# A change to a kernel

A Trainium2 kernel in Tile for eight cores. Each change is traced through the code before it is run; then its result is given, and at the end why.

## The inputs

From the reference program:

~~~python
kernel_name = 'mk_sandwich_d1_jaxref_r4_60825c'
~~~

The reference program's inputs, by name, type and shape, before any split over the cores:

~~~text
L0_attn_hidden_states: bfloat16 [4, 1024, 512]
L0_attn_Wq: bfloat16 [2048, 512]
L0_attn_bq: bfloat16 [2048]
L0_attn_Wk: bfloat16 [512, 512]
L0_attn_bk: bfloat16 [512]
L0_attn_Wv: bfloat16 [512, 512]
L0_attn_bv: bfloat16 [512]
L0_attn_Wo: bfloat16 [512, 2048]
L0_ffn_gate_w: bfloat16 [32, 512]
L0_ffn_bias_corr: bfloat16 [32]
L0_ffn_up_w: bfloat16 [32, 256, 512]
L0_ffn_down_w: bfloat16 [32, 512, 256]
L0_ffn_shared_up_w: bfloat16 [1024, 512]
L0_ffn_shared_down_w: bfloat16 [512, 1024]
~~~

## The kernel

This version passes the check below.

~~~python
import contextlib
import numpy as np
import concourse.bass as bass
import concourse.tile as tile
from concourse import mybir
from concourse.libnrt import PhysicalAddress, get_dma_mask_from_physical, logical_to_physical_core_id
F = mybir.dt.float32
B = mybir.dt.bfloat16
U32 = mybir.dt.uint32
A = mybir.AluOpType
AF = mybir.ActivationFunctionType
X = mybir.AxisListType.X
PSUM = bass.MemoryType.PSUM
POOL = mybir.EngineType.Pool
GROUPS = [list(range(8))]
PAD = -(2.0 ** 99)
HIT = -(2.0 ** 100)
def input_shard_spec():
    c8 = ("core_a", "core_b", "hbm")
    return {
        "L0_attn_hidden_states": (("core_a", "core_b"), "hbm", None),
        "L0_attn_Wq": (c8, None),
        "L0_attn_Wk": (c8, None),
        "L0_attn_Wv": (c8, None),
        "L0_attn_Wo": (None, c8),
        "L0_ffn_up_w": (c8, None, None),
        "L0_ffn_down_w": (c8, None, None),
        "L0_ffn_shared_up_w": (c8, None),
        "L0_ffn_shared_down_w": (None, c8),
    }
def _phys(arm, rank):
    return logical_to_physical_core_id(arm.logical - arm.logical % 8 + rank)
def _mask(arm, src, dst):
    return get_dma_mask_from_physical(_phys(arm, src), _phys(arm, dst))
def _send(cc, arm, dst_rank, out_ap, in_ap, sem, **kw):
    pa = PhysicalAddress.from_phys(_phys(arm, dst_rank))
    cc.remote_dma(out_ap, in_ap, remote_sem=sem, pid=pa.pnc, routing_id=pa.rid,
                  dma_engine_mask=_mask(arm, arm.logical % 8, dst_rank), **kw)
def _constants():
    p = np.arange(128)
    e, rt = p // 32, p % 32
    c = {}
    c["ident"] = np.eye(128)
    c["tri"] = (p[:, None] <= p[None, :])
    same = e[:, None] == e[None, :]
    c["pre"] = same & (rt[:, None] < rt[None, :])
    c["inc"] = same & (rt[:, None] <= rt[None, :])
    c["iota"] = np.tile(np.arange(256)[None, :], (128, 1))
    c["row"] = 128 * rt[:, None]
    cb = np.concatenate([np.asarray(v, np.float32) for v in c.values()], 1)
    cols, off = {}, 0
    for k, v in c.items():
        cols[k] = (off, v.shape[1])
        off += v.shape[1]
    f = {}
    f["slot"] = p[:, None] + 128 * np.arange(2)[None, :]
    f["trash"] = 3968.0 + p[:, None] + 128 * (np.arange(8)[None, :] % 2)
    cf = np.concatenate([np.asarray(v, np.float32) for v in f.values()], 1)
    off = 0
    for k, v in f.items():
        cols[k] = (off, v.shape[1])
        off += v.shape[1]
    return cb, cf, cols
def kernel(tc, ins, outs):
    import ml_dtypes
    nc = tc.nc
    V = nc.vector
    i = {k[3:]: v[tuple(slice(None) for _ in v.shape)] for k, v in ins.items()}
    out = outs[0][:, :, :]
    xin = i["attn_hidden_states"]
    cb_, cf_, ccol = _constants()
    ctb = nc.inline_tensor(cb_.astype(ml_dtypes.bfloat16), name="ctb")
    ctf = nc.inline_tensor(cf_, name="ctf")
    xg = nc.dram_tensor("xg", [4096, 512], B)
    dense = nc.dram_tensor("dense", [4096 + 256, 512], B)
    with contextlib.ExitStack() as st:
        sb = st.enter_context(tc.tile_pool(name="sb", bufs=1))
        wk = st.enter_context(tc.tile_pool(name="wk", bufs=2))
        ps = st.enter_context(tc.tile_pool(name="ps", bufs=1, space=PSUM))
        def trp():
            return ps.tile([128, 8, 128], B, name="tr", tag="mm", bufs=4)
        def mmp(shape):
            return ps.tile(shape, F, name="mm", tag="mm", bufs=4)
        def pair(which):
            return ps.tile([128, 2, 512], F, name="pr" + which, tag="pr" + which)
        def after(dma, ins):
            tc.add_manual_dep(dma.ins, ins.ins.name,
                              mybir.DependencyInfo(mybir.DependencyClass.Sync, mybir.DependencyReason.DATA),
                              reason="the send takes the DMA engines first")
        def transpose8(blocks, dst, eng):
            tp = trp()
            for n, b_ in enumerate(blocks):
                nc.tensor.transpose(tp[:, n, :], b_, ident)
            n = len(blocks)
            if eng == "a":
                nc.scalar.copy(dst, tp[:, 0:n, :])
            else:
                V.tensor_copy(dst, tp[:, 0:n, :])
        nc.scalar.preload_act_table_set("natural_log_exp_and_others")
        x = sb.tile([128, 4, 512], B, name="x")
        cst = sb.tile([128, cb_.shape[1]], B, name="cst")
        csf = sb.tile([128, cf_.shape[1]], F, name="csf")
        early = sb.tile([128, 16384], B, name="early", tag="FIN")
        def part_of(o, cnt, pat=None, **kw):
            ap = early[:, o:o + cnt]
            return ap.rearrange(pat, **kw) if pat else ap
        xnT = part_of(0, 2048, "p (a f) -> p a f", a=4)
        wkvn = part_of(2048, 1024, "p (n f) -> p n f", n=2)
        wkvs = part_of(3072, 512)
        wkv = part_of(6144, 4096, "p (r f) -> p r f", r=8)
        wqs = part_of(10240, 1024)
        won = part_of(11264, 1024, "p (a f) -> p a f", a=4)
        sun = part_of(12288, 512)
        sdn = part_of(12800, 512, "p (a f) -> p a f", a=4)
        wqn = part_of(13312, 1024, "p (a f) -> p a f", a=2)
        xT = part_of(14336, 2048, "p (t a f) -> p t a f", t=4, a=4)
        eun = sb.tile([128, 4, 2, 512], B, name="eun", tag="HS")
        edn = sb.tile([128, 4, 4, 256], B, name="edn", tag="YE")
        ld = nc.sync.dma_start
        la = nc.scalar.dma_start
        ld(out=cst[:, 0:128], in_=ctb[:, 0:128])
        for n, name in enumerate(("attn_Wk", "attn_Wv")):
            la(out=wkvn[0:64, n, :], in_=i[name])
        for t in range(4):
            ld(out=x[:, t, :], in_=xin[0, t * 128:(t + 1) * 128, :])
        ld(out=wqn, in_=i["attn_Wq"].rearrange("(h p) c -> p h c", p=128))
        gwn = sb.tile([32, 512], B, name="gwn")
        la(out=gwn[:], in_=i["ffn_gate_w"])
        brow = sb.tile([2, 1024], B, name="brow")
        V.memset(brow[:, 0:512], 1.0)
        bqn = sb.tile([16, 128], B, name="bqn")
        gbr = sb.tile([1, 32], B, name="gbr")
        nc.gpsimd.dma_start(out=brow[0:1, 0:512], in_=i["attn_bk"].unsqueeze(0))
        nc.gpsimd.dma_start(out=brow[0:1, 512:1024], in_=i["attn_bv"].unsqueeze(0))
        ld(out=won, in_=i["attn_Wo"].rearrange("(o p) e -> p o e", p=128))
        ld(out=sun, in_=i["ffn_shared_up_w"])
        ld(out=sdn, in_=i["ffn_shared_down_w"].rearrange("(o p) e -> p o e", p=128))
        nc.gpsimd.dma_start(out=bqn[:], in_=i["attn_bq"].rearrange("(h d) -> h d", d=128))
        nc.gpsimd.dma_start(out=gbr[:], in_=i["ffn_bias_corr"].unsqueeze(0))
        ld(out=cst[:, 128:], in_=ctb[:, 128:])
        ld(out=csf[:], in_=ctf[:])
        zero = sb.tile([128, 544], B, name="zero")
        nc.gpsimd.memset(zero[:], 0.0)
        def C(name):
            o, n = ccol[name]
            return (csf if name in ("slot", "trash") else cst)[:, o:o + n]
        ident = C("ident")
        iota = C("iota")
        ones = sb.tile([128, 128], B, name="ones")
        V.memset(ones[:], 1.0)
        wu = sb.tile([128, 512], B, name="wu")
        V.memset(wu[:], 0.0)
        def const(v, name):
            t_ = sb.tile([128, 1], F, name=name)
            V.memset(t_[:], v)
            return t_
        eps5, eps6, neg1, one = const(1e-5, "eps5"), const(1e-6, "eps6"), const(-1.0, "neg1"), const(1.0, "one")
        def ln_stats(src, name, mv=None):
            s6 = wk.tile([128, 6], F, name=name + "6", tag="s6")
            V.bn_stats(s6[:], src)
            if mv is None:
                mv = wk.tile([128, 2], F, name=name + "mv", tag="mv")[:]
            V.bn_aggr(mv, s6[:])
            rs = wk.tile([128, 1], F, name=name + "rs", tag="rs", bufs=4)
            nc.scalar.activation(rs[:], mv[:, 1:2], AF.Ln, bias=eps5[:])
            nc.scalar.activation(rs[:], rs[:], AF.Exp, scale=-0.5)
            return mv, rs
        st.enter_context(tc.manual_schedule(engines={mybir.EngineType.PE, mybir.EngineType.Activation, mybir.EngineType.DVE, POOL}))
        xn = sb.tile([128, 4, 512], B, name="xn", tag="N")
        mvx = sb.tile([128, 4, 2], F, name="mvx")
        big = sb.tile([128, 16384], B, name="big", tag="BIG")
        sqT = big[:, 0:8192].rearrange("p (h f) -> p h f", h=16)
        wqT = big[:, 8192:16384].rearrange("p (h c f) -> p h c f", h=16, c=4)
        wqd = big[:, 8192:16384].rearrange("p (r f) -> p r f", r=8)
        def xn_turn(t, eng):
            transpose8([xn[:, t, cc * 128:cc * 128 + 128] for cc in range(4)], xnT[:, :, t * 128:t * 128 + 128], eng)
        tp = trp()
        for n in range(2):
            for cc in range(4):
                nc.tensor.transpose(tp[:, n * 4 + cc, 0:64], wkvn[0:64, n, cc * 128:cc * 128 + 128], ident[0:64, 0:64])
        nc.scalar.copy(wkvs.rearrange("p (a f) -> p a f", a=8), tp[:, :, 0:64])
        def warm(n):
            wp = pair("n")
            for _ in range(n):
                nc.tensor.matmul(wp[:, 0, :], lhsT=ones[:], rhs=wu[:], start=True, stop=True)
        warm(4)
        with tc.collective(replica_groups=GROUPS, shared_outs=[wkv], sems=1, stream="wkv") as cc_:
            (s0,) = cc_.sems
            inc = cc_.remote_dma_broadcast_einops(wkv, wkvs, remote_sem=s0, repeat="R p f -> S p R f")
            cc_.wait_inc(s0, inc, acquire=[wkv])
        def ln1(t):
            _, rs = ln_stats(x[:, t, :], f"l1{t}", mvx[:, t, :])
            return lambda: V.tensor_scalar(xn[:, t, :], x[:, t, :], mvx[:, t, 0:1], rs[:], A.subtract, A.mult)
        turn = [ln1(0), ln1(1)]
        turn[0]()
        turn[1]()
        transpose8([wqn[:, h, cc * 128:cc * 128 + 128] for h in range(2) for cc in range(4)],
                   wqs.rearrange("p (h f) -> p h f", f=128), "a")
        with tc.collective(replica_groups=GROUPS, shared_outs=[wqd], sems=1, stream="wq") as cc_:
            (s0,) = cc_.sems
            inc = cc_.remote_dma_broadcast_einops(wqd, wqs, remote_sem=s0, repeat="R p f -> S p R f")
            wq_sent = cc_.last_trigger
            cc_.wait_inc(s0, inc, acquire=[wqd])
        after(ld(out=eun[:], in_=i["ffn_up_w"].rearrange("e (h p) d -> p e h d", p=128)), wq_sent)
        after(ld(out=edn[:], in_=i["ffn_down_w"].rearrange("e (o p) h -> p e o h", p=128)), wq_sent)
        turn = [ln1(2), ln1(3)]
        turn[0]()
        turn[1]()
        xn_turn(0, "a")
        xn_turn(1, "a")
        gwp = trp()
        for cc in range(4):
            nc.tensor.transpose(gwp[:, cc, 0:32], gwn[:, cc * 128:cc * 128 + 128], ident[0:32, 0:32])
        gwT = sb.tile([128, 4, 32], B, name="gwT")
        V.tensor_copy(gwT[:], gwp[:, 0:4, 0:32])
        bvp = mmp([128, 512])
        nc.tensor.matmul(bvp[:], lhsT=ones[0:1, :], rhs=brow[0:1, 512:1024], start=True, stop=True)
        bvb = sb.tile([128, 4, 128], F, name="bvb")
        nc.scalar.copy(bvb[:].rearrange("p g e -> p (g e)"), bvp[:])
        bqp = trp()
        nc.tensor.transpose(bqp[:, 0, 0:16], bqn[:], ident[0:16, 0:16])
        bq = sb.tile([128, 16], F, name="bq")
        bq1 = sb.tile([128, 16], F, name="bq1")
        V.tensor_copy(bq[:], bqp[:, 0, 0:16])
        V.tensor_scalar(bq1[:], bq[:], 1.0, None, A.add)
        warm(2)
        xn_turn(2, "a")
        xn_turn(3, "v")
        wonp = sb.tile([128, 2, 4, 128], B, name="wonp")
        for a in range(2):
            for hh in range(2):
                for c in range(2):
                    nc.gpsimd.tensor_copy(wonp[:, a, :, 64 * c + 32 * hh:64 * c + 32 * hh + 32],
                                          won[:, :, 128 * hh + 64 * a + 32 * c:128 * hh + 64 * a + 32 * c + 32])
        def wkvT(n, cc):
            return wkv[:, :, n * 256 + cc * 64:n * 256 + cc * 64 + 64]
        sk = sb.tile([128, 4, 512], B, name="sk", tag="S")
        vx = sb.tile([128, 4, 4, 129], B, name="vx", tag="T")
        nc.gpsimd.memset(vx[:, :, :, 128:129], 1.0)
        for t in range(4):
            kp = mmp([128, 512])
            for cc in range(4):
                nc.tensor.matmul(kp[:], lhsT=xnT[:, cc, t * 128:t * 128 + 128], rhs=wkvT(0, cc), start=cc == 0, stop=False)
            nc.tensor.matmul(kp[:], lhsT=ones[0:2, :], rhs=brow[:, 0:512], start=False, stop=True)
            ek = wk.tile([128, 512], B, name="ek", tag="em")
            nc.scalar.activation(ek[:], kp[:], AF.Exp, bias=neg1[:])
            V.scalar_tensor_tensor(out=sk[:, t, :], in0=ek[:], scalar=1.0, in1=kp[:], op0=A.min, op1=A.max)
            vp = mmp([128, 512])
            for cc in range(4):
                nc.tensor.matmul(vp[:], lhsT=xnT[:, cc, t * 128:t * 128 + 128], rhs=wkvT(1, cc), start=cc == 0, stop=cc == 3)
            V.tensor_tensor(vx[:, t, :, 0:128], vp[:].rearrange("p (g e) -> p g e", g=4), bvb[:], A.add)
        def woT(h):
            return wst[:, h // 2, (h % 2) * 512:(h % 2) * 512 + 512]
        def wg(h):
            return wst[:, h // 2, 1024 + (h % 2) * 64:1024 + (h % 2) * 64 + 64]
        def suT(hb, cc):
            return sst[:, hb, cc * 128:cc * 128 + 128]
        def sdT(hb):
            return sst[:, hb, 512:1024]
        kv = sb.tile([128, 4, 129], B, name="kv")
        ksb = sb.tile([128, 4, 32], B, name="ksb")
        def qhead(h):
            qp = mmp([128, 512])
            for cc in range(4):
                nc.tensor.matmul(qp[:], lhsT=wqT[:, h, cc, :], rhs=xnT[:, cc, :], start=cc == 0, stop=cc == 3)
            eq = wk.tile([128, 512], B, name="eq", tag="eq", bufs=3)
            nc.scalar.activation(eq[:], qp[:], AF.Exp, bias=bq[:, h:h + 1])
            em = wk.tile([128, 512], B, name="em", tag="em")
            V.tensor_scalar(em[:], eq[:], 1.0, None, A.min)
            V.scalar_tensor_tensor(out=sqT[:, h, :], in0=qp[:], scalar=bq1[:, h:h + 1], in1=em[:], op0=A.add, op1=A.max)
        rr = {}
        def norm(j):
            np_ = pair("n")[:, 0, :]
            for q4 in range(4):
                nc.tensor.matmul(np_[32 * q4:32 * q4 + 32, :], lhsT=ksb[:, j // 2, :], rhs=sqT[:, 2 * j + q4 % 2, :],
                                 start=True, stop=True, tile_position=(0, 32 * q4))
            r = rr[j] = wk.tile([128, 512], F, name="r", tag="r")
            nc.scalar.activation(r[:], np_, AF.Ln, bias=eps6[:])
            nc.scalar.activation(r[:], r[:], AF.Exp, scale=-1.0)
        def attend(j):
            ap_ = pair("a")
            for a in range(2):
                for q4 in range(4):
                    c0 = 64 * a + 32 * (q4 // 2)
                    nc.tensor.matmul(ap_[32 * q4:32 * q4 + 32, a, :], lhsT=kv[:, j // 2, c0:c0 + 32], rhs=sqT[:, 2 * j + q4 % 2, :],
                                     start=True, stop=True, tile_position=(0, 32 * q4))
            V.tensor_tensor(sqT[:, 2 * j:2 * j + 2, :], ap_[:], rr[j][:].unsqueeze(1).broadcast_to([128, 2, 512]), A.mult)
        zps = {}
        def proj(t, heads=range(16)):
            if t not in zps:
                zps[t] = (mmp([128, 512])[:], mmp([128, 64])[:]) if t == 0 else (lambda q: (q[:, 0, :], q[:, 1, 0:64]))(pair("na"[t % 2]))
            z, lz = zps[t]
            for h in heads:
                at = sqT[:, h, t * 128:t * 128 + 128]
                nc.tensor.matmul(z, lhsT=at, rhs=woT(h), start=h == 0, stop=h == 15)
                nc.tensor.matmul(lz, lhsT=at, rhs=wg(h), start=h == 0, stop=h == 15)
        gbg = sb.tile([128, 2, 32], F, name="gbg")
        gb, ngs = gbg[:, 0, :], gbg[:, 1, :]
        lx = sb.tile([128, 4, 32], F, name="lx")
        def gate_terms():
            gbp = mmp([128, 2, 32])
            nc.tensor.matmul(gbp[:, 0, :], lhsT=ones[0:1, :], rhs=gbr[:], start=True, stop=True)
            for cc in range(4):
                nc.tensor.matmul(gbp[:, 1, :], lhsT=ones[:], rhs=gwT[:, cc, :], start=cc == 0, stop=cc == 3)
            V.tensor_copy(gb, gbp[:, 0, :])
            V.tensor_scalar(ngs, gbp[:, 1, :], -1.0, None, A.mult)
            lxp = mmp([128, 4, 32])
            for t in range(4):
                for cc in range(4):
                    nc.tensor.matmul(lxp[:, t, :], lhsT=xT[:, t, cc, :], rhs=gwT[:, cc, :], start=cc == 0, stop=cc == 3)
            V.tensor_copy(lx[:], lxp[:])
        qhead(0)
        qhead(1)
        kvs = sb.tile([128, 516], B, name="kvs")
        for g2 in range(2):
            kvp = mmp([128, 2, 129])
            for gg in range(2):
                g = g2 * 2 + gg
                for t in range(4):
                    nc.tensor.matmul(kvp[:, gg, :], lhsT=sk[:, t, g * 128:g * 128 + 128], rhs=vx[:, t, g, :], start=t == 0, stop=t == 3)
            if g2:
                V.tensor_copy(kvs[:, g2 * 258:g2 * 258 + 258], kvp[:].rearrange("p g e -> p (g e)"))
            else:
                nc.scalar.copy(kvs[:, g2 * 258:g2 * 258 + 258], kvp[:].rearrange("p g e -> p (g e)"))
        kvr = sb.tile([128, 516], B, name="kvr")
        with tc.collective(replica_groups=GROUPS, shared_outs=[kvr[:]], sems=1, stream="kv") as cc_:
            (s0,) = cc_.sems
            for arm in tc.SwitchCoreId([POOL], n=128):
                r_ = arm.logical % 8
                _send(cc_, arm, r_ ^ 1, kvr[:], kvs[:], s0)
                cc_.wait_inc(s0, _mask(arm, r_ ^ 1, r_).bit_count(), acquire=[kvr[:]])
        wst = sb.tile([128, 8, 1152], B, name="wst", tag="WO")
        sst = sb.tile([128, 8, 1024], B, name="sst")
        wos = sb.tile([128, 1152], B, name="wos")
        sos = sb.tile([128, 1024], B, name="sos")
        transpose8([wonp[:, h, ob, :] for h in range(2) for ob in range(4)],
                   wos[:, 0:1024].rearrange("p (h f) -> p h f", f=128), "v")
        transpose8([sun[:, cc * 128:cc * 128 + 128] for cc in range(4)] + [sdn[:, ob, :] for ob in range(4)],
                   sos[:].rearrange("p (h f) -> p h f", f=128), "a")
        wgp = mmp([128, 2, 32])
        for h in range(2):
            for ob in range(4):
                nc.tensor.matmul(wgp[:, h, :], lhsT=wonp[:, h, ob, :], rhs=gwT[:, ob, :], start=ob == 0, stop=ob == 3)
        wgo = wos[:, 1024:1152].rearrange("p (h a f) -> p h a f", h=2, a=2)
        V.tensor_copy(wgo[:, :, 0, :], wgp[:])
        V.tensor_tensor(wgo[:, :, 1, :], wgp[:], wgo[:, :, 0, :], A.subtract)
        with tc.collective(replica_groups=GROUPS, shared_outs=[wst[:]], sems=1, stream="wo") as cc_:
            (s0,) = cc_.sems
            inc = cc_.remote_dma_broadcast_einops(wst[:], wos[:], remote_sem=s0, repeat="R p f -> S p R f")
            cc_.wait_inc(s0, inc, acquire=[wst[:]])
        with tc.collective(replica_groups=GROUPS, shared_outs=[sst[:]], sems=1, stream="sh") as cc_:
            (s0,) = cc_.sems
            inc = cc_.remote_dma_broadcast_einops(sst[:], sos[:], remote_sem=s0, repeat="R p f -> S p R f")
            wo_sent = cc_.last_trigger
            cc_.wait_inc(s0, inc, acquire=[sst[:]])
        dflat = dense[:, :].rearrange("(a b) c -> a (b c)", b=34).rearrange("a (n f) -> a n f", n=32)
        for n in range(4):
            after(ld(out=dflat[:, 8 * n:8 * n + 8, :], in_=zero[:].unsqueeze(1).broadcast_to([128, 8, 544])), wo_sent)
        for j in range(8):
            if j == 1:
                V.tensor_tensor(kv[:].rearrange("p g e -> p (g e)"), kvs[:], kvr[:], A.add)
                V.tensor_copy(ksb[:], kv[:, :, 128:129].broadcast_to([128, 4, 32]))
            if j > 0:
                qhead(2 * j)
                qhead(2 * j + 1)
            if j > 1:
                attend(j - 2)
            if j > 0:
                norm(j - 1)
        for t in (0, 2):
            transpose8([x[:, t + k, cc * 128:cc * 128 + 128] for k in range(2) for cc in range(4)],
                       xT[:, t:t + 2].rearrange("p t a f -> p (t a) f"), "a")
        proj(0, range(0, 4))
        attend(6)
        norm(7)
        gate_terms()
        proj(0, range(4, 10))
        attend(7)
        proj(0, range(10, 14))
        x1 = sb.tile([128, 4, 512], F, name="x1")
        x1n = sb.tile([128, 4, 512], B, name="x1n", tag="S")
        x1T = sb.tile([128, 4, 512], B, name="x1T", tag="T")
        mall = sb.tile([128, 32, 4], B, name="mall")
        wall = sb.tile([128, 32, 4], B, name="wall")
        gsp = sb.tile([128, 4, 12], F, name="gsp")
        mkp = sb.tile([128, 4, 36], F, name="mkp")
        m8 = sb.tile([128, 2, 4, 8], F, name="m8")
        nc.gpsimd.memset(gsp[:], PAD)
        nc.gpsimd.memset(mkp[:], PAD)
        nc.gpsimd.memset(mkp[:, :, 32:33], HIT)
        scp = sb.tile([128, 4, 33], F, name="scp")
        nc.gpsimd.memset(scp[:, :, 32:33], 1e-20)
        cs = sb.tile([128, 4], F, name="cs")
        xgp = xg[:, :].rearrange("(r t p) c -> t r p c", r=8, t=4)
        def norms(t):
            zp, lz = zps[t]
            u = x1[:, t, :]
            s6 = wk.tile([128, 6], F, name=f"s6{t}", tag="s6")
            V.bn_stats(s6[:], zp)
            yield
            mv = wk.tile([128, 2], F, name=f"mv{t}", tag="mva")
            V.bn_aggr(mv[:], s6[:])
            rs = wk.tile([128, 1], F, name=f"rsa{t}", tag="rsa")
            nc.scalar.activation(rs[:], mv[:, 1:2], AF.Ln, bias=eps5[:])
            nc.scalar.activation(rs[:], rs[:], AF.Exp, scale=-0.5)
            yield
            V.scalar_tensor_tensor(out=u, in0=zp, scalar=rs[:], in1=x[:, t, :], op0=A.mult, op1=A.add)
            V.tensor_tensor(cs[:, t:t + 1], mv[:, 0:1], rs[:], A.mult)
            yield
            nmu = wk.tile([128, 1], F, name="nmu", tag="nmu")
            V.scalar_tensor_tensor(out=nmu[:], in0=cs[:, t:t + 1], scalar=-1.0, in1=mvx[:, t, 0:1], op0=A.mult, op1=A.subtract)
            sq = wk.tile([128, 512], B, name="sq", tag="eq", bufs=3)
            rs2 = wk.tile([128, 1], F, name=f"rsb{t}", tag="rsb")
            nc.scalar.activation(sq[:], u, AF.Square, bias=nmu[:], accum_out=rs2[:])
            nc.scalar.activation(rs2[:], rs2[:], AF.Ln, scale=1.0 / 512, bias=eps5[:])
            nc.scalar.activation(rs2[:], rs2[:], AF.Exp, scale=-0.5)
            lg = wk.tile([128, 32], F, name="lg", tag="lg")
            V.scalar_tensor_tensor(out=lg[:], in0=lz[:, 0:32], scalar=rs[:], in1=lx[:, t, :], op0=A.mult, op1=A.add)
            yield
            V.scalar_tensor_tensor(out=lg[:], in0=lz[:, 32:64], scalar=rs[:], in1=lg[:], op0=A.mult, op1=A.add)
            yield
            V.scalar_tensor_tensor(out=lg[:], in0=ngs, scalar=nmu[:], in1=lg[:], op0=A.mult, op1=A.subtract)
            sc = scp[:, t, 0:32]
            nc.scalar.activation(sc, lg[:], AF.Exp, scale=rs2[:])
            nc.scalar.activation(sc, sc, AF.Ln, bias=one[:])
            nc.scalar.activation(sc, sc, AF.Exp, scale=-1.0)
            yield
            nr = wk.tile([128, 1], F, name="nr", tag="nr")
            V.tensor_tensor(nr[:], nmu[:], rs2[:], A.mult)
            nc.scalar.activation(x1n[:, t, :], u, AF.Identity, scale=rs2[:], bias=nr[:])
            yield
        def route(t0):
            tt = slice(t0, t0 + 2)
            sc = scp[:, tt, 0:32]
            scc = wk.tile([128, 2, 32], F, name="scc", tag="scc")
            V.tensor_tensor(scc[:], sc, gb.unsqueeze(1).broadcast_to([128, 2, 32]), A.add)
            yield
            v4 = scc[:].rearrange("p t (g k) -> p (t g) k", k=4)
            mx = wk.tile([128, 16, 2], F, name="mx", tag="mx")
            sm = wk.tile([128, 16, 2], F, name="sm", tag="sm")
            V.tensor_tensor(mx[:], v4[:, :, 0:2], v4[:, :, 2:4], A.max)
            V.tensor_tensor(sm[:], v4[:, :, 0:2], v4[:, :, 2:4], A.add)
            yield
            ga = wk.tile([128, 16], F, name="ga", tag="ga")
            gm = wk.tile([128, 16], F, name="gm", tag="gm")
            V.tensor_tensor(ga[:], mx[:, :, 0], mx[:, :, 1], A.add)
            V.tensor_tensor(gm[:], sm[:, :, 0], sm[:, :, 1], A.max)
            yield
            V.tensor_tensor(gsp[:, tt, 0:8], ga[:].rearrange("p (t g) -> p t g", g=8), gm[:].rearrange("p (t g) -> p t g", g=8), A.max)
            yield
            for t in (t0, t0 + 1):
                V.max(m8[:, 0, t, :], gsp[:, t, :])
            yield
            V.memset(m8[:, 0, tt, 4:8], PAD)
            yield
            gr = wk.tile([128, 2, 12], F, name="gr", tag="gr")
            for t in (t0, t0 + 1):
                V.match_replace(gr[:, t - t0, :], m8[:, 0, t, :], gsp[:, t, :], HIT)
            yield
            for t in (t0, t0 + 1):
                V.scalar_tensor_tensor(out=mkp[:, t, 0:32].rearrange("p (g k) -> p g k", k=4),
                                       in0=gr[:, t - t0, 0:8].unsqueeze(2).broadcast_to([128, 8, 4]), scalar=HIT,
                                       in1=v4[:, 8 * (t - t0):8 * (t - t0) + 8], op0=A.is_equal, op1=A.mult)
            yield
            for t in (t0, t0 + 1):
                V.max(m8[:, 1, t, :], mkp[:, t, :])
            yield
            V.memset(m8[:, 1, tt, 4:8], PAD)
            yield
            mr = wk.tile([128, 2, 36], F, name="mr", tag="mr")
            for t in (t0, t0 + 1):
                V.match_replace(mr[:, t - t0, :], m8[:, 1, t, :], mkp[:, t, :], HIT)
            yield
            w = wk.tile([128, 2, 33], F, name="w", tag="w")
            ss = wk.tile([128, 2, 2], F, name="ss", tag="ss")
            for t in (t0, t0 + 1):
                V.scalar_tensor_tensor(out=w[:, t - t0, :], in0=mr[:, t - t0, 0:33], scalar=HIT, in1=scp[:, t, :],
                                       op0=A.is_equal, op1=A.mult, accum_out=ss[:, t - t0, 0:1])
            V.tensor_scalar(mall[:, :, tt], mr[:, :, 0:32].rearrange("p t e -> p e t"), HIT, None, A.is_equal)
            yield
            V.reciprocal(ss[:, :, 1], ss[:, :, 0])
            yield
            V.scalar_tensor_tensor(out=wall[:, :, tt].rearrange("p e t -> p t e"), in0=w[:, :, 0:32], scalar=2.5,
                                   in1=ss[:, :, 1:2].broadcast_to([128, 2, 32]), op0=A.mult, op1=A.mult)
            yield
        def together(*gens):
            gens = list(gens)
            while gens:
                for g in list(gens):
                    if next(g, gens) is gens:
                        gens.remove(g)
        def zipped(first, second):
            for _ in first:
                next(second, None)
        def spread(cc_, a):
            inc = cc_.remote_dma_broadcast_einops(xgp[a], x1n[:, a, :], remote_sem=cc_.sems[a], repeat="R p f -> S R p f", exact_deps=True)
            cc_.wait_inc(cc_.sems[a], inc, acquire=[xgp[a]])
        euT = sb.tile([128, 4, 2, 4, 128], B, name="euT")
        edT = sb.tile([128, 4, 2, 512], B, name="edT")
        xx = sb.tile([128, 8192], B, name="xx", tag="WO")
        xe = xx[:, 0:4096].rearrange("p (s f) -> p s f", s=8)
        xeT = xx[:, 4096:8192].rearrange("p (e c f) -> p e c f", e=4, c=4)
        hs = sb.tile([128, 8, 512], B, name="hs")
        def blocks(n, bank=None):
            e = n // 2
            tp = ps.tile([128, 8, 128], B, name="tr" + bank, tag="pr" + bank) if bank else trp()
            if n % 2 == 0:
                src = [eun[:, e, hb, cc * 128:cc * 128 + 128] for hb in range(2) for cc in range(4)]
                dst = euT[:, e, :, :, :].rearrange("p h c f -> p (h c) f")
            else:
                src = [edn[:, e, ob, hb * 128:hb * 128 + 128] for hb in range(2) for ob in range(4)]
                dst = edT[:, e, :, :].rearrange("p h (o f) -> p (h o) f", f=128)
            for k, b_ in enumerate(src):
                nc.tensor.transpose(tp[:, k, :], b_, ident)
            return lambda: nc.scalar.copy(dst, tp[:])
        def x1_turn(t, k):
            tp = trp()
            for c8 in range(4 * k):
                nc.tensor.transpose(tp[:, c8, :], x1n[:, t + c8 // 4, c8 % 4 * 128:c8 % 4 * 128 + 128], ident)
            return lambda: nc.scalar.copy(x1T[:, :, t * 128:(t + k) * 128].rearrange("p c (t f) -> p t c f", t=k),
                                          tp[:, 0:4 * k, :].rearrange("p (t c) f -> p t c f", t=k))
        def squared_relu(dst, h, half=False):
            rl = wk.tile([128, 256 if half else 512], B, name="rl", tag="em")
            nc.scalar.activation(rl[:], h, AF.Relu)
            V.scalar_tensor_tensor(out=dst, in0=h, scalar=0.0, in1=rl[:], op0=A.max, op1=A.mult)
        def share_up(hb, on_act=False, between=None):
            up = mmp([128, 512])
            for cc in range(4):
                if cc == 2 and between:
                    between()
                nc.tensor.matmul(up[:], lhsT=suT(hb, cc), rhs=x1T[:, cc, :], start=cc == 0, stop=cc == 3)
            def done():
                if on_act:
                    rl = wk.tile([128, 512], F, name="rl2", tag="r")
                    nc.scalar.activation(rl[:], up[:], AF.Relu)
                    nc.scalar.activation(hs[:, hb, :], rl[:], AF.Square)
                else:
                    squared_relu(hs[:, hb, :], up[:])
            return done
        with tc.collective(replica_groups=GROUPS, shared_outs=[xg[:, :]], sems=4, stream="xg") as cc_:
            proj(0, range(14, 16))
            proj(1)
            together(norms(0))
            spread(cc_, 0)
            proj(2)
            together(norms(1))
            spread(cc_, 1)
            r01 = route(0)
            proj(3)
            zipped(norms(2), r01)
            spread(cc_, 2)
            cp_ = [blocks(0)]
            early_turns = [x1_turn(0, 2), x1_turn(2, 1)]
            cp_.append(blocks(1))
            for k, _ in enumerate(norms(3)):
                next(r01, None)
                if k == 1:
                    for done in early_turns:
                        done()
            spread(cc_, 3)
            x1_turn(3, 1)()
        cp_ += [blocks(2, "n"), blocks(3, "a")]
        r23 = route(2)
        for done in cp_:
            done()
        together(r01, r23)
        cwp = mmp([128, 2, 128])
        nc.tensor.matmul(cwp[:, 0, :], lhsT=mall[:].rearrange("p e t -> p (e t)"), rhs=C("tri"), start=True, stop=True)
        nc.tensor.matmul(cwp[:, 1, :], lhsT=wall[:].rearrange("p e t -> p (e t)"), rhs=ident, start=True, stop=True)
        cw = sb.tile([128, 2, 128], B, name="cw")
        V.tensor_copy(cw[:], cwp[:])
        win = sb.tile([128, 2, 128], B, name="win")
        with tc.collective(replica_groups=GROUPS, shared_outs=[win[:]], sems=1, stream="wt") as cc_:
            (s0,) = cc_.sems
            inc = cc_.remote_dma_broadcast_einops(win[:].rearrange("p a f -> p (a f)"), cw[:].rearrange("p a f -> p (a f)"), remote_sem=s0,
                                                  rearrange="R (S e t) f -> S (e R t) f", sizes=dict(e=4, t=4))
            cc_.wait_inc(s0, inc, acquire=[win[:]])
        sup = share_up(0, True)
        cin, wsl = win[:, 0, :], win[:, 1, :]
        cpp = mmp([128, 2])
        nc.tensor.matmul(cpp[:, 0:1], lhsT=C("pre"), rhs=cin[:, 127:128], start=True, stop=True)
        nc.tensor.matmul(cpp[:, 1:2], lhsT=C("inc"), rhs=cin[:, 127:128], start=True, stop=True)
        cpi = sb.tile([128, 2], F, name="cpi")
        V.tensor_copy(cpi[:], cpp[:])
        oa = sb.tile([128, 256], B, name="oa")
        oh = sb.tile([128, 256], B, name="oh")
        cpb = sb.tile([128, 128], B, name="cpb")
        nc.scalar.activation(cpb[:], ones[:], AF.Copy, scale=cpi[:, 0:1])
        V.tensor_scalar(oa[:], iota, cpi[:, 1:2], None, A.is_ge)
        V.scalar_tensor_tensor(out=oh[:], in0=iota, scalar=cpi[:, 0:1], in1=oa[:], op0=A.is_ge, op1=A.subtract)
        sup()
        blocks(4, "n")()
        il = sb.tile([128, 8], F, name="il")
        gidx = sb.tile([128, 8], U32, name="gidx")
        def ohs(s):
            e, hf = s // 2, s % 2
            return oh[32 * e:32 * e + 32, hf * 128:hf * 128 + 128], slice(32 * e, 32 * e + 32)
        part = sb.tile([128, 4, 8, 512], B, name="part", tag="BIG")
        dv = dense[0:4096, :].rearrange("(s t p) c -> t s p c", s=8, t=4)
        fin = early[:].rearrange("p (r f) -> p r f", r=8)
        rs_block = contextlib.ExitStack()
        rs = rs_block.enter_context(tc.collective(replica_groups=GROUPS, shared_outs=[part[:], fin[:, 1:8, :]], sems=11, stream="rs"))
        for e in range(4):
            if e == 1:
                cp_ = [blocks(5, "a")]
            if e == 2:
                sup = share_up(1, True)
                cp_[0]()
                sup()
            gp = mmp([128, 2, 129])
            for hf in range(2):
                l_, pr = ohs(2 * e + hf)
                tp_ = (pr.start, 0)
                nc.tensor.matmul(gp[:, hf, 0:128], lhsT=l_, rhs=cin[pr, :], start=True, stop=False, tile_position=tp_)
                nc.tensor.matmul(gp[:, hf, 0:128], lhsT=l_, rhs=cpb[pr, :], start=False, stop=True, tile_position=tp_)
                nc.tensor.matmul(gp[:, hf, 128:129], lhsT=l_, rhs=C("row")[pr, :], start=True, stop=True, tile_position=tp_)
            for hf in range(2):
                s = 2 * e + hf
                j1 = wk.tile([128, 128], B, name="j1", tag="j1")
                V.tensor_scalar(j1[:], gp[:, hf, 0:128], C("slot")[:, hf:hf + 1], 0.0, A.is_le, A.add, accum_out=il[:, s:s + 1])
            s2 = slice(2 * e, 2 * e + 2)
            V.tensor_tensor(gidx[:, s2], il[:, s2], gp[:, :, 128], A.add)
            for s in (2 * e, 2 * e + 1):
                nc.gpsimd.indirect_dma_start(out=xe[:, s, :], out_offset=None, in_=xg[:, :],
                                             in_offset=bass.IndirectOffsetOnAxis(ap=gidx[:, s:s + 1], axis=0))
        blocks(6, "n")()
        blocks(7, "a")()
        gqs = [pair("n"), pair("a")]
        def gq(s):
            return gqs[s // 4][:, s // 2 % 2, s % 2 * 128:s % 2 * 128 + 128]
        for s in range(8):
            l_, pr = ohs(s)
            nc.tensor.matmul(gq(s), lhsT=l_, rhs=wsl[pr, :], start=True, stop=True, tile_position=(pr.start, 0))
        ws = sb.tile([128, 8], F, name="ws")
        inv = sb.tile([128, 8], F, name="inv")
        sidx = sb.tile([128, 8], U32, name="sidx")
        def weights(e):
            for s in (2 * e, 2 * e + 1):
                j2 = wk.tile([128, 128], F, name="j2", tag="j2")
                V.scalar_tensor_tensor(out=j2[:], in0=iota[:, 0:128], scalar=il[:, s:s + 1], in1=gq(s), op0=A.is_equal, op1=A.mult, accum_out=ws[:, s:s + 1])
        ht = sb.tile([128, 4, 2, 256], B, name="ht", tag="N")
        ye = sb.tile([128, 8, 512], B, name="ye", tag="YE")
        def fetch(e):
            for hf in range(2):
                transpose8([xe[:, e * 2 + hf, cc * 128:cc * 128 + 128] for cc in range(4)],
                           xeT[:, e, :, hf * 128:hf * 128 + 128], "va"[hf])
        def up_e(e):
            hps = [mmp([128, 256])[:] for _ in range(2)] if e == 0 else [None, None]
            if e:
                hp = mmp([128, 2, 256])
                hps = [hp[:, hb, :] for hb in range(2)]
            for hb in range(2):
                for cc in range(4):
                    nc.tensor.matmul(hps[hb], lhsT=euT[:, e, hb, cc, :], rhs=xeT[:, e, cc, :], start=cc == 0, stop=cc == 3)
            if e:
                squared_relu(ht[:, e, :, :].rearrange("p h f -> p (h f)"), hp[:].rearrange("p h f -> p (h f)"))
            else:
                for hb in range(2):
                    squared_relu(ht[:, e, hb, :], hps[hb], True)
        def down_e(e):
            if e == 0:
                yps = [mmp([128, 512])[:] for _ in range(2)]
            else:
                yp = pair("na"[e % 2])
                yps = [yp[:, hf, :] for hf in range(2)]
            first = None
            for hf in range(2):
                for hb in range(2):
                    nc.tensor.matmul(yps[hf], lhsT=ht[:, e, hb, hf * 128:hf * 128 + 128], rhs=edT[:, e, hb, :], start=hb == 0, stop=hb == 1)
            for hf in range(2):
                s = e * 2 + hf
                if hf:
                    V.tensor_scalar(ye[:, s, :], yps[hf], ws[:, s:s + 1], None, A.mult)
                else:
                    nc.scalar.activation(ye[:, s, :], yps[hf], AF.Copy, scale=ws[:, s:s + 1])
                sc_ = nc.gpsimd.indirect_dma_start(out=dense[:, :], out_offset=bass.IndirectOffsetOnAxis(ap=sidx[:, s:s + 1], axis=0),
                                                   in_=ye[:, s, :], in_offset=None, compute_op=A.add)
                if hf:
                    tc.declare_no_dep(sc_.ins, first.ins, reason="the two halves of an expert hold different tokens")
                first = sc_
        sup2 = share_up(2)
        fetch(0)
        weights(0)
        V.tensor_scalar(inv[:], il[:], 128.0, None, A.is_ge)
        V.tensor_tensor(inv[:], inv[:], C("trash"), A.mult)
        V.tensor_tensor(sidx[:], inv[:], gidx[:], A.add)
        up_e(0)
        fetch(1)
        down_e(0)
        sup2()
        up_e(1)
        for e in range(1, 4):
            weights(e)
        sup = share_up(3)
        fetch(2)
        down_e(1)
        sup()
        up_e(2)
        sup = share_up(4)
        fetch(3)
        down_e(2)
        sup()
        up_e(3)
        sup = share_up(5)
        down_e(3)
        sup()
        for hb in range(6, 8):
            share_up(hb)()
        sps = []
        def share_down(t):
            sps.append(mmp([128, 512])[:])
            for hb in range(8):
                nc.tensor.matmul(sps[t], lhsT=hs[:, hb, t * 128:t * 128 + 128], rhs=sdT(hb), start=hb == 0, stop=False)
        for t in range(3):
            share_down(t)
        def piece(a):
            inc = rs.remote_dma_broadcast_einops(part[:, a], dv[a], remote_sem=rs.sems[a], rearrange="R S p f -> S p R f", local_sem=rs.sems[8])
            rs.wait_inc(rs.sems[a], inc, acquire=[part[:, a]])
        for a in range(3):
            piece(a)
        ov = out.rearrange("b s c -> (b s) c").rearrange("(r t p) c -> t p r c", t=4, p=128)
        def give(arm, t, done):
            cols = slice(t * 512, t * 512 + 512)
            _send(rs, arm, 0, fin[:, arm.logical % 8, cols], fin[:, 0, cols], rs.sems[4 + t], local_sem=done)
        for t in range(4):
            if t == 1:
                share_down(3)
            sp = sps[t]
            for r_ in range(8):
                nc.tensor.matmul(sp, lhsT=ident, rhs=part[:, t, r_, :], start=False, stop=r_ == 7)
            mv, rsf = ln_stats(sp, f"l4{t}")
            nm = wk.tile([128, 1], F, name="nm", tag="nm")
            V.tensor_tensor(nm[:], mv[:, 0:1], rsf[:], A.mult)
            zz = wk.tile([128, 512], F, name="zz", tag="r")
            V.scalar_tensor_tensor(out=zz[:], in0=sp, scalar=rsf[:], in1=x1[:, t, :], op0=A.mult, op1=A.add)
            V.scalar_tensor_tensor(out=nm[:], in0=nm[:], scalar=-1.0, in1=cs[:, t:t + 1], op0=A.mult, op1=A.subtract)
            cols = slice(t * 512, t * 512 + 512)
            nc.scalar.activation(fin[:, 0, cols], zz[:], AF.Identity, bias=nm[:])
            if t == 0:
                for arm in tc.SwitchCoreId([POOL], n=128):
                    if arm.logical % 8:
                        give(arm, 0, rs.sems[9])
                piece(3)
        for arm in tc.SwitchCoreId([POOL], n=128):
            r_ = arm.logical % 8
            if r_:
                for t in range(1, 4):
                    give(arm, t, rs.sems[10])
                n = _mask(arm, r_, 0).bit_count()
                rs.wait_inc(rs.sems[9], n, acquire_for_writing=[fin[:, 0, 0:512]], block_collective=True)
                rs.wait_inc(rs.sems[10], 3 * n, acquire_for_writing=[fin[:, 0, 512:2048]], block_collective=True)
            else:
                rs.wait_entry_barrier(synchronizes=[fin[:, 1:8, :]])
                for t in range(4):
                    rs.wait_inc(rs.sems[4 + t], sum(_mask(arm, k, 0).bit_count() for k in range(1, 8)), acquire=[fin[:, 1:8, t * 512:t * 512 + 512]])
        for arm in tc.SwitchCoreId([mybir.EngineType.SP], n=128):
            if arm.logical % 8 == 0:
                for t in range(4):
                    nc.sync.dma_start(out=ov[t], in_=fin[:, :, t * 512:t * 512 + 512])
        rs.wait_inc(rs.sems[8], 4 * nc.gpsimd.remote_dma_broadcast_local_sem_inc, acquire_for_writing=[dense[:, :]], block_collective=True)
        rs_block.close()
~~~

## The check

Each version is built for the chip and then run in the instruction-level simulator with its race detector on. The run must end, and the outputs must be finite and agree with the reference within bounds. A version can fail by a data race, a semaphore race, a deadlock, NaN or inf, wrong values, a read of memory that it has not written, or a refusal by the build. The simulator fills memory that was never written with NaN and refuses most reads of bytes that still belong to an earlier tile. Tile gives a tile its slot at its first write; tiles of one tag take their slots in the order in which the code first writes them, while other ready work may be reordered; a deadlock over slots is found when the kernel is built. The race detector takes semaphore waits and drains, with what follows from them, as order. Queue order serves between TensorE's matmuls and transposes, except in the row-tile case below; on another engine it does not order a compute instruction's write after an earlier compute instruction's read, whatever the distance. It also counts as data races, when nothing orders them, two engines on one PSUM bank and 32-partition quadrant, reads included; two matmuls from different row tiles of one tiling mode into one bank and quadrant; and two Pool instructions in which different Q7 cores both read or both write the same 16 partitions, the cores being counted from each operand's start partition. A wait on an engine's compute instruction covers its earlier compute instructions. Most reads of SBUF or PSUM bytes last written under another tensor's name are refused, padding included.

## Change 1, to the kernel above

~~~diff
--- before.py
+++ after.py
@@ -623,8 +623,6 @@
             for s in (2 * e, 2 * e + 1):
                 nc.gpsimd.indirect_dma_start(out=xe[:, s, :], out_offset=None, in_=xg[:, :],
                                              in_offset=bass.IndirectOffsetOnAxis(ap=gidx[:, s:s + 1], axis=0))
-        blocks(6, "n")()
-        blocks(7, "a")()
         gqs = [pair("n"), pair("a")]
         def gq(s):
             return gqs[s // 4][:, s // 2 % 2, s % 2 * 128:s % 2 * 128 + 128]
@@ -678,19 +676,22 @@
                 if hf:
                     tc.declare_no_dep(sc_.ins, first.ins, reason="the two halves of an expert hold different tokens")
                 first = sc_
-        sup2 = share_up(2)
-        fetch(0)
+        share_up(2, True)()
         weights(0)
         V.tensor_scalar(inv[:], il[:], 128.0, None, A.is_ge)
         V.tensor_tensor(inv[:], inv[:], C("trash"), A.mult)
         V.tensor_tensor(sidx[:], inv[:], gidx[:], A.add)
+        fetch(0)
+        weights(1)
+        weights(2)
         up_e(0)
         fetch(1)
+        cp_ = [blocks(6), blocks(7)]
         down_e(0)
-        sup2()
+        cp_[0]()
+        cp_[1]()
         up_e(1)
-        for e in range(1, 4):
-            weights(e)
+        weights(3)
         sup = share_up(3)
         fetch(2)
         down_e(1)
~~~

### Trace

1. Diff, in order.
- Hunk 1 removes `blocks(6, "n")()` and `blocks(7, "a")()` before `gqs`: tags `prn` and `pra`, writes to `euT[:,3]` and `edT[:,3]`, reads of `eun` and `edn`.
- Hunk 2a: `sup2 = share_up(2)` becomes `share_up(2, True)()`: one `mm` bank, one `wk` tile of tag `r`, `hs[:,2,:]`.
- Hunk 2b: `fetch(0)` moves behind `weights(0)` and the `sidx` arithmetic. `weights(1)` and `weights(2)` come before `up_e(0)`, and `weights(3)` follows `up_e(1)`.
- Hunk 2c: `cp_ = [blocks(6), blocks(7)]` before `down_e(0)`, with the copies after it. These transposes now sit in tag `mm`.

2. Tags of the removed blocks. With `blocks(6, "n")` gone, the previous holder of `prn` is `blocks(4, "n")()`, and of `pra` it is `blocks(5, "a")`. The first is copied out at once and the second by `cp_[0]()` at `e == 2`. Both ACT copies precede the `gq` matmuls in code, so both slots come free. Could the row-tiled `gq` matmuls collide with older transposes in the same banks? The slot is granted only after the ACT copy, which itself waits for those transposes, so a semaphore chain orders them.

3. Row tiles inside `gqs`. `gq(s)` picks `gqs[s // 4][:, s // 2 % 2, ...]`. For s=0,1 that is `prn` bank 0 with row tile 0; s=2,3 bank 1 with row tile 32; s=4,5 `pra` bank 0 with row tile 64; s=6,7 bank 1 with row tile 96. Each bank sees one row tile, so there is no conflict.

4. `blocks` without a bank. `tp = ... if bank else trp()` handles `None`, but the conditional must not evaluate `"tr" + bank` then. Python evaluates only the chosen arm, and `blocks(0)` takes it earlier. The tile `[128, 8, 128]` in bf16 is 2048 bytes, one bank. PSUM remains 4 + 2 + 2 = 8 banks.

5. `share_up(2, True)()`. `done` takes `rl2` fp32 `[128,512]` in tag `r` (bufs 2), then ACT does Relu from PSUM and Square into `hs[:, 2, :]`. Earlier `r` tiles come from `norm` and `share_up(0/1, True)`, all consumed earlier on program-ordered engines. The value is relu squared, equal in meaning to `max(h,0)*relu(h)`, with an fp32 intermediate. `hs[:,2,:]` is read only in `share_down`. The operands are legal: ACT reads PSUM and writes SBUF.

6. Weights order. `weights(e)` reads `il[:, s]`, filled in the `for e in range(4)` loop, and `gq(s)`, filled by the eight matmuls. Both are complete in code before `weights(0)`. `weights(1)` and `weights(2)` read s=2..5, all written. For each e the consumer is `down_e(e)`, which reads `ws[:, s:s+1]`:
- e=0: written before `down_e(0)`.
- e=2: written long before `down_e(2)`.
- e=3: written before `down_e(1)`, hence before `down_e(3)`.

No column of `ws` is read unwritten.

7. Does `pra` deadlock? `down_e(1)` takes `pair("a")`, so `gqs[1]` (s=4..7) must be finished. Its last reader is `weights(3)`, on DVE right after `up_e(1)` and before `share_up(3)`, `fetch(2)` and `down_e(1)`. DVE reaches it without needing any later PE work. `down_e(2)` takes `prn`, whose readers are `weights(0)` and `weights(1)`; those are done. The slots come free.

8. Tag `YE`. `edn` and `ye` share one slot (bufs=1). `ye` is first written by ACT in `down_e(0)` at s=0. The moved `blocks(7)` reads `edn[:, 3, ...]`. If those transposes came after the first write of `ye`, the slot would never be free. They are issued inside `cp_ = [blocks(6), blocks(7)]`, ahead of `down_e(0)`; only the copies from PSUM are deferred, and those no longer touch `edn`. So `edn` is released by PE work that precedes the write. Tag `HS` (`eun`) has no other tile.

9. `mm` slots, 4 banks. First writes in order: U2, f0a, f0b, h0, h1, f1a, f1b, b6, b7, y0, y1, then `hp` of `up_e(1)`.
- b6 and b7 need two earlier tiles released. h0 and h1 are released by the Relu and DVE steps of `up_e(0)`, which stand before in code; U2, f0a and f0b are gone too.
- y0 and y1 need f1a and f1b, freed by the copies of `fetch(1)` on DVE and ACT, also before.
- Then b6, b7, y0 and y1 may fill all four. `hp` waits for one of them: y0 by the ACT `ye` scaling, y1 by DVE, b6 and b7 by the ACT copies.

10. Are those releases reachable? ACT order: Relu/Square of U2, `fetch(0)` half, two Relus, `fetch(1)` half, `ye` s=0, copy b6, copy b7, Relu of `up_e(1)`. `ye` s=0 needs y0's matmuls, which stand on PE before `hp`. They need `ht[:,0]`, written by DVE after `weights(1)` and `weights(2)`, which need `gq` and `il`. DVE next has the `fetch(1)` copy, then `ye` s=1, then `up_e(1)`. No engine waits for something placed behind its own waiter.

11. Contents of the delayed blocks. `euT[:,3]` is first read by `up_e(3)` and `edT[:,3]` by `down_e(3)`. The ACT copies precede `up_e(1)`, so both are written, and Tile's read-after-write tracking carries the wait. The deferred closures bind `dst` and `tp` per call, so the list holds the right pair.

12. Gather and scatter. `fetch(0)` still reads `xe[:, 0..1, :]` after the gathers. `sidx` is computed before `down_e(0)` scatters with it, from `il` and `gidx`, as needed. Scatter order, `declare_no_dep` and all `rs` semaphores keep their lines, and no remote wait was moved or removed.

13. Bank sharing between engines. The Trainium skill's PSUM page calls two engines in one bank and quadrant an error. ACT copying b6 and DVE reading y1 use separate tiles, hence separate banks. Within U2 only ACT now reads, which is one reader fewer than before. `weights(1..2)` on DVE reads `prn`/`pra` while PE works in `mm`, again different banks.

14. Weighing. No fault was found. The riskiest new access is the late read of `edn` by `blocks(7)` against the `YE` slot of `ye`. It is closed by `cp_ = [blocks(6), blocks(7)]` standing before `down_e(0)`. The next riskiest is four full `mm` banks at `up_e(1)`, closed by the copies standing before it. The forecast is that the version passes.

Verdict before the run: it passes the check (chance of passing: 91 in 100).

### Result

The version passed the check.

## Why change 1 passed

A near version deadlocked:

~~~text
concourse.bass_interp.DeadlockException: Deadlock detected!
Tile ye_1562 (needed by I-1641, InstActivation from kernel.py::673) is waiting for a slot of tag 'YE' of pool 'sb' (bufs=1); all of that tag's slots are held by edn_109.
Tile tr_1662 (needed by I-1663, InstMatmult from kernel.py::514) is waiting for a slot of tag 'mm' of pool 'ps' (bufs=4); all of that tag's slots are held by mm_1635, mm_1636, mm_1650, tr_1626.
If the tiles on a line above must be live at the same time, raise bufs= for their tag or give some of them another tag.
[cut]
~~~

From that version to this one:

~~~diff
--- before.py
+++ after.py
@@ -687,9 +687,9 @@
         up_e(0)
         fetch(1)
-        cp_ = [blocks(6)]
+        cp_ = [blocks(6), blocks(7)]
         down_e(0)
         cp_[0]()
+        cp_[1]()
         up_e(1)
-        blocks(7)()
         weights(3)
         sup = share_up(3)
~~~

The riskiest place is the bufs=1 tag `YE`. `ye` takes the slot of `edn`, and `blocks(7)` is the last reader of `edn`. The passing version issues those transposes in `cp_ = [blocks(6), blocks(7)]`, ahead of `down_e(0)`, whose first ACT write starts `ye`. Only the copies out of PSUM come later.

The order of `mm` tiles completes the argument: b6, b7, y0 and y1 find their banks once h0, h1, f1a and f1b are released. All of these are released by work placed earlier.

The near version called `blocks(7)()` after `up_e(1)`. The message shows `ye_1562` waiting for the slot held by `edn_109`, and `tr_1662` waiting for an `mm` slot held by `mm_1635`, `mm_1636`, `mm_1650` and `tr_1626`. Likely these are y0, y1, the `hp` of `up_e(1)` and the tile of `blocks(6)`, and `tr_1662` is the tile of `blocks(7)`. Their ACT readers stand at or behind the blocked `ye` write, and y1's DVE write of `ye` needs the same slot, so the cycle closes.

The deciding rule is in the message: a tile waits for a slot of its tag to be released. The build finds this deadlock, so no program reaches a chip.

The trace in hindsight. The forecast was right. Step 8 decided it, with steps 9 and 10 closing the `mm` tag.

Step 8 overstates one point: "the slot would never be free". The late transposes are PE work that needs only an `mm` slot; the message shows the cycle closing because all 4 `mm` slots were held as well. A late `blocks(7)` with a free `mm` slot was not run.

The recounted figures hold: 8 PSUM banks and 2048 bytes per `tr` tile. The pass settles the open doubts about `gqs` in `pra`, the late `weights(3)` and the full `mm` tag at `up_e(1)`.

To carry over. When transposes that read a staging tile are moved later, check that they are issued before the first write of the tile that shares its bufs=1 tag, and that their own PSUM tag has a slot whose release does not wait behind that write.
